# Message sums spread over PSUM quadrants, ScalarE round copies moved between the key comparisons, and gather issue on the Pool queue

A Trainium2 kernel in raw Bass, reviewed for correctness before it was run.

## The reference

~~~python
import numpy as np
import jax
import jax.numpy as jnp
def _softmax(x, axis=-1):
    return jax.nn.softmax(x, axis=axis)
def _gelu(x):
    return jax.nn.gelu(x, approximate=True)
def _silu(x):
    return jax.nn.silu(x)
def _sigmoid(x):
    return jax.nn.sigmoid(x)
def _layernorm(x, axis=-1, eps=1e-05):
    m = jnp.mean(x, axis=axis, keepdims=True)
    v = jnp.var(x, axis=axis, keepdims=True)
    return (x - m) / jnp.sqrt(v + eps)
def _scatter_add(tgt, idx, src, axis=0):
    return tgt.at[idx].add(src)
def _segment_sum(src, seg, n):
    return jax.ops.segment_sum(src, seg, n)
kernel_name = 'mk_gnn_preln_d1_gnn_r8_5a7bb6'
def setup_inputs(seed: int=0):
    np.random.seed(seed)
    _w = jnp.asarray
    def _rec_inputs():
        import jax
        import jax.numpy as jnp
        _gk = jax.random.key(seed)
        x = 0.0001712 + 1 * jax.random.normal(jax.random.fold_in(_gk, 1), (12500, 16), jnp.float32)
        src = jax.random.randint(jax.random.fold_in(_gk, 2), (400000,), 0, 12500, jnp.int32)
        dst = jax.random.randint(jax.random.fold_in(_gk, 3), (400000,), 0, 12500, jnp.int32)
        _o = jnp.argsort(dst, stable=True)
        src = src[_o]
        dst = dst[_o]
        edge_attr_8 = 0.000714719 + 1.00021 * jax.random.normal(jax.random.fold_in(_gk, 11), (400000, 8), jnp.float32)
        return (x, src, dst, edge_attr_8)
    x, src, dst, edge_attr_8 = _rec_inputs()
    def _L0_gnn_setup():
        import jax, jax.numpy as jnp
        import numpy as np
        N_NODES = 6250
        N_EDGES = 50000
        D = 16
        E_FEAT = 8
        N_LAYERS = 3
        BN_EPS = 1e-05
        def _nnconv(x, src, dst, edge_attr, ew, eb, rw, rb):
            W = (edge_attr @ ew + eb).reshape(edge_attr.shape[0], x.shape[1], rw.shape[1])
            xj = x[src]
            msg = jnp.einsum('ei,eio->eo', xj, W)
            agg = jax.ops.segment_sum(msg, dst, num_segments=x.shape[0])
            return agg + x @ rw + rb
        def _batchnorm(x, gamma, beta):
            mean = jnp.mean(x, axis=0)
            var = jnp.mean(jnp.square(x - mean), axis=0)
            return (x - mean) * jax.lax.rsqrt(var + BN_EPS) * gamma + beta
        key = jax.random.key(seed)
        ks = jax.random.split(key, 12)
        x = jax.random.normal(ks[0], (N_NODES, D), dtype=jnp.float32)
        edge_index = jax.random.randint(ks[1], (2, N_EDGES), 0, N_NODES, dtype=jnp.int64)
        edge_attr = jax.random.normal(ks[2], (N_EDGES, E_FEAT), dtype=jnp.float32)
        s = 0.1
        edge_w = jax.random.normal(ks[3], (N_LAYERS, E_FEAT, D * D), dtype=jnp.float32) * s
        edge_b = jax.random.normal(ks[4], (N_LAYERS, D * D), dtype=jnp.float32) * s
        root_w = jax.random.normal(ks[5], (N_LAYERS, D, D), dtype=jnp.float32) * s
        root_b = jax.random.normal(ks[6], (N_LAYERS, D), dtype=jnp.float32) * s
        bn_gamma = jnp.ones((N_LAYERS - 1, D), dtype=jnp.float32)
        bn_beta = jnp.zeros((N_LAYERS - 1, D), dtype=jnp.float32)
        pred_w = jax.random.normal(ks[7], (D, D), dtype=jnp.float32) * s
        pred_b = jax.random.normal(ks[8], (D,), dtype=jnp.float32) * s
        return {'x': x, 'edge_index': edge_index, 'edge_attr': edge_attr, 'edge_w': edge_w, 'edge_b': edge_b, 'root_w': root_w, 'root_b': root_b, 'bn_gamma': bn_gamma, 'bn_beta': bn_beta, 'pred_w': pred_w, 'pred_b': pred_b}
    _L0_gnn_all = _L0_gnn_setup()
    _L0_gnn_in = {k: v for k, v in _L0_gnn_all.items() if k in ('edge_w', 'edge_b', 'root_w', 'root_b', 'bn_gamma', 'bn_beta', 'pred_w', 'pred_b')}
    del _L0_gnn_all
    return {'x': x, 'src': src, 'dst': dst, 'edge_attr_8': edge_attr_8, 'L0_gnn_edge_w': _L0_gnn_in['edge_w'], 'L0_gnn_edge_b': _L0_gnn_in['edge_b'], 'L0_gnn_root_w': _L0_gnn_in['root_w'], 'L0_gnn_root_b': _L0_gnn_in['root_b'], 'L0_gnn_bn_gamma': _L0_gnn_in['bn_gamma'], 'L0_gnn_bn_beta': _L0_gnn_in['bn_beta'], 'L0_gnn_pred_w': _L0_gnn_in['pred_w'], 'L0_gnn_pred_b': _L0_gnn_in['pred_b']}
def reference(x, src, dst, edge_attr_8, L0_gnn_edge_w, L0_gnn_edge_b, L0_gnn_root_w, L0_gnn_root_b, L0_gnn_bn_gamma, L0_gnn_bn_beta, L0_gnn_pred_w, L0_gnn_pred_b):
    import jax
    import jax.numpy as jnp
    def _L0_gnn_ref(x, edge_index, edge_attr, edge_w, edge_b, root_w, root_b, bn_gamma, bn_beta, pred_w, pred_b):
        import jax, jax.numpy as jnp
        import numpy as np
        N_NODES = 6250
        N_EDGES = 50000
        D = 16
        E_FEAT = 8
        N_LAYERS = 3
        BN_EPS = 1e-05
        def _nnconv(x, src, dst, edge_attr, ew, eb, rw, rb):
            W = (edge_attr @ ew + eb).reshape(edge_attr.shape[0], x.shape[1], rw.shape[1])
            xj = x[src]
            msg = jnp.einsum('ei,eio->eo', xj, W)
            agg = jax.ops.segment_sum(msg, dst, num_segments=x.shape[0])
            return agg + x @ rw + rb
        def _batchnorm(x, gamma, beta):
            mean = jnp.mean(x, axis=0)
            var = jnp.mean(jnp.square(x - mean), axis=0)
            return (x - mean) * jax.lax.rsqrt(var + BN_EPS) * gamma + beta
        src, dst = (edge_index[0], edge_index[1])
        h = x
        for i in range(N_LAYERS - 1):
            h = _nnconv(h, src, dst, edge_attr, edge_w[i], edge_b[i], root_w[i], root_b[i])
            h = _batchnorm(h, bn_gamma[i], bn_beta[i])
            h = jax.nn.relu(h)
        h = _nnconv(h, src, dst, edge_attr, edge_w[-1], edge_b[-1], root_w[-1], root_b[-1])
        h = jax.nn.relu(h)
        return h @ pred_w + pred_b
    edge_index = jnp.stack([src, dst])
    h = jnp.maximum(_layernorm(x, axis=-1), 0.0)
    x = x + _L0_gnn_ref(h, edge_index, edge_attr_8, L0_gnn_edge_w, L0_gnn_edge_b, L0_gnn_root_w, L0_gnn_root_b, L0_gnn_bn_gamma, L0_gnn_bn_beta, L0_gnn_pred_w, L0_gnn_pred_b)
    return x
_drawn_inputs = setup_inputs
def setup_inputs(seed=0):
    import zlib
    import numpy as np
    out = dict(_drawn_inputs(seed))
    spreads = {'L0_gnn_bn_gamma': (1.0, 0.2), 'L0_gnn_bn_beta': (0.0, 0.1)}
    factors = {'L0_gnn_root_b': 7.314}
    for name, (base, spread) in spreads.items():
        noise = np.random.default_rng([zlib.crc32(name.encode()), seed]).standard_normal(out[name].shape)
        drawn = base * np.exp(spread * noise) if base else spread * noise
        out[name] = jnp.asarray(drawn.astype(out[name].dtype))
    for name, factor in factors.items():
        out[name] = (out[name] * factor).astype(out[name].dtype)
    return out
~~~

## The kernel before

This version passed the check below.

Parts that the change does not touch are left out, as marked.

~~~python
from contextlib import ExitStack
import concourse.bass as bass
from concourse import mybir
P = 128
ALU = mybir.AluOpType
ACT = mybir.ActivationFunctionType
AX_X = mybir.AxisListType.X
F32 = mybir.dt.float32
F32R = mybir.dt.float32r
I16 = mybir.dt.int16
I32 = mybir.dt.int32
U8 = mybir.dt.uint8
TILES = 25
RUN = 5
BLOCKS = TILES // RUN
PICKED = 10
FETCHED = TILES - PICKED
FOLD = 4
FOLD_BITS = 2
BANKS = 4
SLOTS = 5
PAIR = 2
GANG = 4
SPAN = 100
SHIFTS = 4
QUAD = 4
PARTS = (slice(0, 5), slice(5, 10))
HALF = 5
KEYS = 3
TURNS = 3
BREATH = 7
TRIPLE = 3
WIN = 32
FAR_WIN = 112
NODE_P = 125
ROOM = 4
SUB = 4
EPS = 1e-5
CREDIT = SLOTS
def gnn_kernel(nc, x, src, dst, edge_attr, edge_w, edge_b, root_w, root_b, gamma, beta, pred_w, pred_b, out):
    N, D = x.shape
    E, F = edge_attr.shape
    L = edge_w.shape[0]
    FD = F * D
    GE = P * TILES
    G = E // GE
    BODIES = G // SLOTS
    PER = N // NODE_P
    CHUNKS = PER // SUB
    CN = NODE_P * SUB
    NB = G * BLOCKS
    R = -(-NB // GANG)
    QROUNDS = QUAD * BLOCKS // GANG
    FAR = -(-N // FAR_WIN)
    assert E == G * GE and G == BODIES * SLOTS and FD == P and D * (F + 1) <= 512
    assert GANG * WIN == P and QROUNDS * SPAN <= 512 and FETCHED % RUN == PICKED % RUN == 0 and NB == BLOCKS * G
    assert N == NODE_P * PER and PER == CHUNKS * SUB and CHUNKS % SLOTS == 0 and CN <= 512
    FINE = -(-N // (P * FOLD))
    SELW = FINE * D
    assert SELW <= 512
    table = nc.dram_tensor("node_table", [N, D], F32, kind="Internal").ap()
    keys = nc.dram_tensor("edge_keys", [G * PICKED, P], I16, kind="Internal").ap()
# ... lines 63 to 65 left out
    with ExitStack() as ctx:
        def sb(name, shape, dt=F32):
            return ctx.enter_context(nc.sbuf_tensor(name, shape, dt))
        def ps(name, shape):
            return ctx.enter_context(nc.psum_tensor(name, shape, F32))
        def sem(name):
            return ctx.enter_context(nc.semaphore(name))
        idx = [sb(f"idx{u}", [P, FETCHED], I32) for u in range(SLOTS)]
        ea = [sb(f"ea{u}", [P, TILES, F]) for u in range(SLOTS)]
        WIDTH = D + FD
        TAKEN = slice(FETCHED, TILES)
# ... lines 77 to 95 left out
        NODES = FOLD * SELW
# ... lines 97 to 104 left out
        GP = G * PICKED
        USED = max(PER * D, NODES)
# ... lines 107 to 129 left out
        rb_all = sb("rb_all", [D, L])
        w_now = sb("w_now", [P, D])
        eb_now = sb("eb_now", [D, D])
        rw_now = sb("rw_now", [D, D])
        gam = sb("gam", [D, L - 1])
# ... lines 135 to 144 left out
        z = [sb(f"z{i}", [P, D + FD]) for i in range(PAIR)]
        zT = sb("zT", [P, QROUNDS, SPAN])
        zxT = sb("zxT", [D, QROUNDS, SPAN])
        low_c = sb("low_c", [G, BLOCKS])
        ones = sb("ones", [P, P])
# ... lines 150 to 155 left out
        bn_m = sb("bn_m", [D, 2])
        bn_d = sb("bn_d", [D, 1])
        bn_r = sb("bn_r", [D, 1])
        bn_a = sb("bn_a", [D, 1])
        bn_t = sb("bn_t", [D, 1])
        bn_b = sb("bn_b", [D, 1])
        bn_diag = sb("bn_diag", [D, 2 * D])
        far_idx, far_ea, far_rel = (
            distance[i][:].rearrange("p a b -> p (a b)").bitcast(dt)[:, 0:n]
            for i, dt, n in ((0, I32, RUN), (1, F32, RUN * F), (2, F32, RUN)))
        far_ea = far_ea.rearrange("p (j f) -> p j f", f=F)
        far_hot = spread[:].rearrange("p a b c -> p (a b c)")[:, 0:RUN * FAR_WIN].rearrange("p (j w) -> p j w", w=FAR_WIN)
        far_z = z[0][0:FAR_WIN, :]
        far_zT = sb("far_zT", [P, FAR_WIN])
        far_zxT = sb("far_zxT", [D, FAR_WIN])
        far_col = sb("far_col", [P, 1])
        far_col_i = sb("far_col_i", [P, 1], I32)
        bank = [ps(f"bank{i}", [P, 512]) for i in range(8)]
        QUADS = -(-G // QUAD)
        p_z = [bank[i][:, 0:D + FD] for i in range(PAIR)]
        p_zT, p_zxT = bank[2][:, 0:SPAN], bank[2][0:D, SPAN:2 * SPAN]
        p_agg = bank[2][0:D, 0:QROUNDS * SPAN].rearrange("d (q w) -> d q w", w=SPAN)
        p_far, p_far_agg = bank[0][0:FAR_WIN, 0:D + FD], bank[1][0:D, 0:FAR_WIN]
        p_farT, p_farxT = bank[2][:, 0:FAR_WIN], bank[2][0:D, FAR_WIN:2 * FAR_WIN]
        p_sel = [bank[3 + i][:, 0:SELW] for i in range(BANKS)]
        p_t = [bank[i][0:NODE_P, 0:SUB * D].rearrange("p (m d) -> p m d", d=D) for i in range(TURNS)]
        WIDE = TILES * F
        assert PAIR * WIDE + FAR_WIN <= 512
        p_ea = [bank[7][:, i * WIDE:(i + 1) * WIDE].rearrange("p (j f) -> p j f", f=F) for i in range(PAIR)]
        p_col = bank[7][:, PAIR * WIDE:PAIR * WIDE + FAR_WIN]
        p_norm = bank[6][0:NODE_P, 0:2 * D]
        p_r = [bank[i][0:D, 0:CN].rearrange("d (m p) -> d m p", m=SUB) for i in range(TURNS, 2 * TURNS)]
        s_const = sem("const_loaded")
        s_dst = sem("dst_loaded")
        s_iota = sem("iota_done")
        s_v = sem("vector_step")
        s_base = sem("base_step")
        s_baseT = sem("base_step_of_tensor")
        s_flag = sem("flag_ready")
        s_ident = sem("ident_ready")
        s_var = sem("variance_ready")
        s_std = sem("std_ready")
        s_rows = sem("rows_ready")
# ... lines 199 to 271 left out
        def quad_rounds(q):
            return range(q * QROUNDS, min((q + 1) * QROUNDS, R))
        def landed(eng, layer, g):
            eng.wait_ge(s_gath[g % SLOTS], (layer * BODIES + g // SLOTS + 1) * 16 * FETCHED)
        def ends_quad(g):
# ... lines 277 to 283 left out
        def _(sp):
# ... lines 285 to 291 left out
            sp.dma_start(pw[:], pred_w).then_inc(s_const, 16)
            sp.dma_start(pb[:], pred_b[None, :].to_broadcast([NODE_P, D])).then_inc(s_const, 16)
            def write_table(layer):
                sp.wait_ge(s_rows, layer + 1)
# ... lines 296 to 300 left out
                for k in range(FOLD):
                    count = len(range(k, whole, FOLD))
                    sp.dma_start(nodes_raw[:, k, 0:count, :], by_block[:, k::FOLD, :]).then_inc(s_nload, 16)
                sp.dma_start(nodes_raw[0:N - whole * P, whole % FOLD, whole // FOLD, :],
                             table[whole * P:N, :]).then_inc(s_nload, 16)
# ... lines 306 to 325 left out
            AHEAD = 2
            def load_others(layer):
# ... lines 328 to 333 left out
                far = farthest(sp)
                with sp.If(far > WIN - 1):
                    load_far(layer)
                sp.sem_inc(s_mark, 1)
# ... lines 338 to 358 left out
        def _(pool):
            pool.iota(col_i[:], [[1, P]], base=0, channel_multiplier=0).then_inc(s_iota, 1)
            pool.iota(row_i[:], [[0, 1]], base=0, channel_multiplier=1).then_inc(s_iota, 1)
            for k in range(FOLD):
                pool.iota(low_id_i[:, k:k + 1], [[0, 1]], base=k * P, channel_multiplier=1).then_inc(s_iota, 1)
            def gather_far(layer):
                with pool.Fori(0, NB) as n:
                    pool.wait_ge(s_fload, (layer * NB + n) * 32 + 32)
                    apart(pool)
                    for j in range(RUN):
                        pool.indirect_dma_start(
                            out=x_far[:, j, 0:D], out_offset=None, in_=table[:, :],
                            in_offset=bass.IndirectOffsetOnAxis(ap=far_idx[:, j:j + 1], axis=0),
                        ).then_inc(s_fgath, 16)
            def gather(layer):
                pool.wait_ge(s_table, layer * 16 + 16)
                apart(pool)
                for b in range(BODIES):
                    for u in range(SLOTS):
                        pool.wait_ge(s_idx[u], (layer * BODIES + b) * 32 + 32)
                        pool.wait_ge(s_seg, layer * G + b * SLOTS + (u + 1))
                        apart(pool)
                        for j in range(FETCHED):
                            if j == BREATH and b * SLOTS + u:
                                landed(pool, layer, b * SLOTS + u - 1)
                            pool.indirect_dma_start(
                                out=xg[u][:, j, :], out_offset=None, in_=table[:, :],
                                in_offset=bass.IndirectOffsetOnAxis(ap=idx[u][:, j:j + 1], axis=0),
                            ).then_inc(s_gath[u], 16)
                far = farthest(pool)
                with pool.If(far > WIN - 1):
                    gather_far(layer)
                pool.sem_inc(s_mark, 1)
            for layer in range(L):
                gather(layer)
        @block.vector
        def _(dve):
            steps = [0]
            def step(ins):
                steps[0] += 1
                ins.then_inc(s_v, 1)
                dve.wait_ge(s_v, steps[0])
            dve.sem_inc(s_dist, 1)
            for _ in range(2 * CREDIT):
                dve.sem_inc(s_low, 1)
            for _ in range(PICKED):
# ... lines 405 to 407 left out
            for _ in range(CREDIT):
                dve.sem_inc(s_prod, 1)
                dve.sem_inc(s_add, 1)
                dve.sem_inc(s_node, 1)
            dve.wait_ge(s_iota, 2 + FOLD)
            nc.vector.tensor_scalar(low_id[:], low_id_i[:], -1.0, None, ALU.mult)
            nc.vector.memset(one[:], 1.0)
            nc.vector.tensor_copy(col[:], col_i[:])
            nc.vector.memset(eps[:], EPS)
            nc.vector.memset(agg[:, N:N + FAR_WIN], 0.0)
            nc.vector.memset(base_f[:, NB:R * GANG], float(-(1 << 14)))
            step(nc.vector.tensor_copy(row[:], row_i[:]))
            nc.vector.tensor_copy(p_col, col[:, 0:FAR_WIN]).then_inc(s_col, 1)
            nc.vector.tensor_scalar(ident[:], col[:], row[:, 0:1], None, ALU.is_equal).then_inc(s_ident, 1)
            dve.wait_ge(s_x, 16)
            step(nc.vector.tensor_reduce(ln_m[:], x_nm, AX_X, ALU.add))
            step(nc.vector.tensor_scalar(ln_m[:], ln_m[:], 1.0 / D, None, ALU.mult))
            ln_mb = ln_m[:].unsqueeze(2).to_broadcast([NODE_P, PER, D])
            step(nc.vector.tensor_tensor(rows, x_nm, ln_mb, ALU.subtract))
            squares = (spread[0:NODE_P, :, :, :].rearrange("p a b c -> p (a b c)")[:, 0:PER * D]
                       .rearrange("p (m d) -> p m d", d=D))
            step(nc.vector.tensor_tensor(squares, rows, rows, ALU.mult))
            nc.vector.tensor_reduce(ln_v[:], squares, AX_X, ALU.add).then_inc(s_var, 1)
            dve.wait_ge(s_std, 1)
            step(nc.vector.reciprocal(ln_r[:], ln_v[:]))
            ln_rb = ln_r[:].unsqueeze(2).to_broadcast([NODE_P, PER, D])
            step(nc.vector.tensor_tensor(rows, rows, ln_rb, ALU.mult))
            clear_tail()
            nc.vector.tensor_scalar(rows, rows, 0.0, None, ALU.max).then_inc(s_rows, 1)
            dve.wait_ge(s_src, 32)
            step(nc.vector.tensor_scalar(src_int, src_pick, 7 + FOLD_BITS, None, ALU.logical_shift_right))
# ... lines 439 to 441 left out
            for c in range(PICKED):
                dve.wait_ge(s_keyT, c + 1)
                nc.vector.tensor_copy(key16[:, c, :], bank[c % 2][0:G, 0:P]).then_inc(s_key16, 1)
            dve.wait_ge(s_dst, 32)
            step(nc.vector.tensor_copy(dst_at, dst_at.bitcast(I32)))
# ... lines 447 to 453 left out
            for c in range(BLOCKS):
                last = nc.vector.tensor_scalar(low_d[:, c * G:(c + 1) * G], ident[0:G, 0:G], low_c[:, c:c + 1], None,
                                               ALU.mult)
            last.then_inc(s_base, 1)
            dve.wait_ge(s_baseT, 2)
            nc.vector.tensor_copy(base_f[:, 0:GANG * G], bank[1][:, 0:GANG * G])
# ... lines 460 to 484 left out
            def root_sums(layer):
                for c, u, n in node_chunks(dve, layer * 2 * CHUNKS):
                    dve.wait_ge(s_root, n + (1 + CREDIT))
                    nc.vector.tensor_scalar(run_of(c), p_r[u % TURNS], rb_all[:, bass.ds(layer, 1)], None,
                                            ALU.add).then_inc(s_node, 1)
                dve.wait_ge(s_node, (layer * 2 + 1) * CHUNKS + CREDIT)
                apart(dve)
            def segments_far(layer):
                with dve.Fori(0, NB) as n:
# ... lines 494 to 496 left out
                    nc.vector.tensor_scalar(far_rel, dst_rel[:, bass.ds(n, 1), :].rearrange("p n j -> p (n j)"),
                                            float(FAR_WIN - WIN), None, ALU.add).then_inc(s_fv, 1)
                    nc.vector.tensor_scalar(far_col[:], base_f[:, bass.ds(n, 1)], float(WIN - FAR_WIN), None,
                                            ALU.add).then_inc(s_fv, 1)
                    dve.wait_ge(s_fload, m0 * 32 + 32)
                    dve.wait_ge(s_fgath, m0 * (16 * RUN) + 16 * RUN)
                    products(x_far, x_far[:, :, 0:D], far_ea).then_inc(s_fprod, 1)
                    with dve.Fori(0, FAR) as w:
                        m = m0 * FAR + w
                        dve.wait_ge(s_fv, done + w * 3 + 2)
                        nc.vector.tensor_scalar(far_rel, far_rel, -float(FAR_WIN), None, ALU.add).then_inc(s_fv, 1)
                        nc.vector.tensor_scalar(far_col[:], far_col[:], float(FAR_WIN), float(N), ALU.add,
                                                ALU.min).then_inc(s_fv, 1)
                        dve.wait_ge(s_fv, done + w * 3 + 4)
                        onehots(far_hot, far_rel).then_inc(s_fhot, 1)
# ... lines 512 to 516 left out
                        dve.wait_ge(s_fmm, m + 1)
                        nc.vector.tensor_tensor(here, here, p_far_agg, ALU.add).then_inc(s_fadd, 1)
                        dve.wait_ge(s_fadd, m + 1)
                        apart(dve)
# ... lines 521 to 546 left out
            def set_masks(layer, b, u):
# ... lines 548 to 550 left out
                nc.vector.tensor_tensor(
                    mask[k % PAIR][:], p_col[:, 0:FINE].unsqueeze(1).to_broadcast([P, PICKED, FINE]),
                    fine[:, g * PICKED:(g + 1) * PICKED].unsqueeze(2).to_broadcast([P, PICKED, FINE]),
                    ALU.is_equal).then_inc(s_mask, 1)
            def take_picks(layer, b, u, half):
                k = layer * G + b * SLOTS + u
                t0, t1 = PARTS[half].start, PARTS[half].stop
                dve.wait_ge(s_mask, k + 1)
                dve.wait_ge(s_xg, k * 2 + half)
                for t in range(t0, t1):
                    dve.wait_ge(s_pick, k * PICKED + t + (1 + PICKED))
# ... lines 562 to 566 left out
                nc.vector.tensor_reduce(xg[u % SLOTS][:, FETCHED + t0:FETCHED + t1, :],
                                        spread[:, 0:t1 - t0, :, :], AX_X, ALU.add).then_inc(s_xg, 1)
            def multiply_picked(layer, b, u):
                k = layer * G + b * SLOTS + u
# ... lines 571 to 573 left out
                products(xw[k % TRIPLE][:, TAKEN, :], xg[u][:, TAKEN, :], p_ea[k % PAIR][:, TAKEN, :])
            def multiply_fetched(layer, b, u):
                k = layer * G + b * SLOTS + u
                landed(dve, layer, b * SLOTS + u)
                here = slice(0, FETCHED)
                products(xw[k % TRIPLE][:, here, :], xg[u][:, here, :],
                         p_ea[k % PAIR][:, here, :]).then_inc(s_prod, 1)
            def set_merges(layer, g):
                for r in rounds_of(g):
                    n = layer * R + r
                    if n >= SHIFTS:
                        dve.wait_ge(s_T, n - SHIFTS + 1)
                    nc.vector.tensor_scalar(merge[r % SHIFTS][:], p_col[:, 0:SPAN], slide[:, r:r + 1], None,
                                            ALU.is_equal).then_inc(s_merge, 1)
            def add_quad(layer, q):
                rounds = quad_rounds(q)
                bases = [dve.value_load(base_i[0:1, r:r + 1], min_val=0, max_val=N - 1) for r in rounds]
                dve.wait_ge(s_mm, layer * QUADS + q + 1)
                for r, base in zip(rounds, bases):
                    here = agg[:, bass.ds(base, SPAN)]
                    dve.wait_ge(s_add, layer * R + r + CREDIT)
                    nc.vector.tensor_tensor(here, here, p_agg[:, r % QROUNDS, :], ALU.add).then_inc(s_add, 1)
            def copy_features(layer, b, u):
                body = layer * BODIES + b + u // SLOTS
                k = layer * G + b * SLOTS + u
                u = u % SLOTS
                dve.wait_ge(s_idx[u], body * 32 + 32)
                dve.wait_ge(s_prod, k + CREDIT - 1)
                nc.vector.tensor_copy(p_ea[k % PAIR], ea[u][:]).then_inc(s_ea, 1)
            def segments(layer):
                copy_features(layer, 0, 0)
                set_masks(layer, 0, 0)
                set_masks(layer, 0, 1)
                take_picks(layer, 0, 0, 0)
                take_picks(layer, 0, 0, 1)
                for b, first, last in bodies(dve):
                    for u in range(SLOTS):
                        another = not (last and u == SLOTS - 1)
                        g = b * SLOTS + u
                        multiply_picked(layer, b, u)
                        multiply_fetched(layer, b, u)
                        set_merges(layer, g)
                        if another:
# ... lines 617 to 619 left out
                            take_picks(layer, b, u + 1, 1)
                        if not (last and u >= SLOTS - 2):
                            set_masks(layer, b, u + 2)
                        if g and ends_quad(g - 1):
                            add_quad(layer, (g - 1) // QUAD)
                add_quad(layer, QUADS - 1)
                dve.wait_ge(s_add, layer * R + (R + CREDIT))
                apart(dve)
                far = farthest(dve)
                with dve.If(far > WIN - 1):
                    segments_far(layer)
                dve.sem_inc(s_mark, 1)
# ... lines 632 to 637 left out
            BN_STEPS = 6
            for layer in range(L - 1):
# ... lines 640 to 670 left out
                assert taken[0] == BN_STEPS
                nc.vector.tensor_scalar(rows, rows, 0.0, None, ALU.max).then_inc(s_rows, 1)
                compare_targets(layer + 1, 0, 0)
                root_sums(layer + 1)
# ... lines 675 to 678 left out
            for c, u, n in node_chunks(dve, (2 * L - 1) * CHUNKS):
                dve.wait_ge(s_root, n + (1 + CREDIT))
                nc.vector.tensor_tensor(rows[:, bass.ds(c * SUB, SUB), :], p_t[u % TURNS],
                                        x_nm[:, bass.ds(c * SUB, SUB), :], ALU.add).then_inc(s_node, 1)
            dve.wait_ge(s_node, 2 * L * CHUNKS + CREDIT)
            nc.vector.tensor_tensor(rows, rows, pb[:].unsqueeze(1).to_broadcast([NODE_P, PER, D]),
                                    ALU.add).then_inc(s_rows, 1)
        @block.scalar
        def _(act):
# ... lines 688 to 712 left out
            normed(0)
            def copy_rounds(layer, g):
                for r in rounds_of(g):
                    n = layer * R + r
                    act.wait_ge(s_seg, layer * G + g + (1 + CREDIT))
                    if n >= PAIR:
                        act.wait_ge(s_T, n - PAIR + 1)
                    nc.scalar.activation(z[r % PAIR][:], p_z[r % PAIR], ACT.Copy).then_inc(s_z, 1)
            def copy_transposed(layer, g):
                for r in rounds_of(g):
                    if r % QROUNDS == 0 and layer + r:
                        act.wait_ge(s_mm, layer * QUADS + r // QROUNDS)
                    act.wait_ge(s_T, layer * R + r + 1)
                    nc.scalar.activation(zT[:, r % QROUNDS, :], p_zT, ACT.Copy)
                    nc.scalar.activation(zxT[:, r % QROUNDS, :], p_zxT, ACT.Copy).then_inc(s_zT, 1)
            def copy_segments_far(layer):
                with act.Fori(0, NB) as n:
                    with act.Fori(0, FAR) as w:
                        m = (layer * NB + n) * FAR + w
                        act.wait_ge(s_fseg, m + 1)
                        nc.scalar.activation(far_z, p_far, ACT.Copy).then_inc(s_fz, 1)
                        act.wait_ge(s_fT, m + 1)
                        nc.scalar.activation(far_zT[:], p_farT, ACT.Copy)
                        nc.scalar.activation(far_zxT[:], p_farxT, ACT.Copy).then_inc(s_fzT, 1)
            def compare_keys(layer, b, u, half):
                body = layer * BODIES + b + u // SLOTS
                k = layer * G + b * SLOTS + u
                u = u % SLOTS
                tiles = PARTS[half]
                act.wait_ge(s_key[u], body * 16 + 16)
                act.wait_ge(s_pick, k * PICKED + tiles.stop)
                before = k * (4 * FOLD) + half * 2 * FOLD
                act.wait_ge(s_dist, before + 1)
                for f in range(FOLD):
                    nc.scalar.activation(distance[f][:, 0:tiles.stop - tiles.start, :], key[u % KEYS][:, tiles, :], ACT.Abs,
                                         bias=low_id[:, f:f + 1]).then_inc(s_dist, 1)
                for f in range(FOLD):
                    act.wait_ge(s_dist, before + f + 2)
                    nc.scalar.activation(low_hot[:, f, tiles, :], distance[f][:, 0:tiles.stop - tiles.start, :], ACT.Relu,
                                                bias=one[:], scale=-1.0).then_inc(s_dist, 1)
                act.wait_ge(s_dist, before + 2 * FOLD + 1)
                act.sem_inc(s_low, 1)
            def copy_picked_rows(layer, b, u):
                k = layer * G + b * SLOTS + u
                act.wait_ge(s_xg, k * 2 + 2)
                act.wait_ge(s_seg, k + CREDIT - 2)
                nc.scalar.activation(xw[k % TRIPLE][:, TAKEN, 0:D], xg[u][:, TAKEN, :], ACT.Copy).then_inc(s_xc, 1)
            def copy_fetched_rows(layer, b, u):
                k = layer * G + b * SLOTS + u
                landed(act, layer, b * SLOTS + u)
                nc.scalar.activation(xw[k % TRIPLE][:, 0:FETCHED, 0:D], xg[u][:, 0:FETCHED, :],
                                     ACT.Copy).then_inc(s_xc, 1)
            def copy_segments(layer):
                for u, half in ((0, 0), (0, 1), (1, 0), (1, 1)):
                    compare_keys(layer, 0, u, half)
                for b, first, last in bodies(act):
                    for u in range(SLOTS):
                        g = b * SLOTS + u
                        if g:
                            copy_rounds(layer, g - 1)
                        copy_picked_rows(layer, b, u)
                        copy_fetched_rows(layer, b, u)
                        if g:
                            copy_transposed(layer, g - 1)
                        if not (last and u >= SLOTS - 2):
                            compare_keys(layer, b, u + 2, 0)
                            compare_keys(layer, b, u + 2, 1)
                copy_rounds(layer, G - 1)
                copy_transposed(layer, G - 1)
                far = farthest(act)
                with act.If(far > WIN - 1):
                    copy_segments_far(layer)
                act.sem_inc(s_mark, 1)
            for layer in range(L - 1):
                copy_segments(layer)
                for c, u, n in node_chunks(act, (layer * 2 + 1) * CHUNKS):
                    act.wait_ge(s_root, n + (1 + CREDIT))
                    nc.scalar.activation(rows[:, bass.ds(c * SUB, SUB), :], p_t[u % TURNS], ACT.Copy).then_inc(s_node, 1)
                act.wait_ge(s_var, layer + 2)
                nc.scalar.activation(bn_d[:], bn_m[:, 1:2], ACT.Sqrt, bias=eps[0:D, :]).then_inc(s_std, 1)
                act.wait_ge(s_bn, layer + 1)
                normed(layer * 2 + 2, bias=bn_b[:], scale=bn_a[:])
            copy_segments(L - 1)
            act.wait_ge(s_bn, L)
            normed(2 * L - 1, chunk=chunk_of)
        @block.tensor
        def _(pe):
            for _ in range(PICKED):
                pe.sem_inc(s_pick, 1)
# ... lines 802 to 807 left out
            for c in range(PICKED):
                if c >= 2:
                    pe.wait_ge(s_key16, c - 1)
                nc.tensor.transpose(bank[c % 2][0:G, 0:P], flat[:, c * G:(c + 1) * G], ident[:]).then_inc(s_keyT, 1)
            def find_bases():
                pe.wait_ge(s_key16, PICKED)
                pe.wait_ge(s_base, 1)
                for c in range(BLOCKS):
                    to = bank[0][0:G, c * P:(c + 1) * P] if c < GANG else bank[2][0:G, 0:P]
                    last = nc.tensor.transpose(to, low_p[:, c * G:(c + 1) * G], ident[:])
                last.then_inc(s_baseT, 1)
                pe.wait_ge(s_base, 2)
                nc.tensor.matmul(bank[1][:, 0:GANG * G], ones[0:G, :], low_d[:, 0:GANG * G], start=True, stop=True)
                nc.tensor.matmul(bank[2][:, P:P + G], ones[0:G, :], low_d[:, GANG * G:NB], start=True,
                                 stop=True).then_inc(s_baseT, 1)
                pe.wait_ge(s_base, 3)
                nc.tensor.transpose(bank[0][0:1, 0:P], far_p[:], ident[:]).then_inc(s_baseT, 1)
            for cb in range(CHUNKS // SLOTS):
                if cb == CHUNKS // SLOTS - 2:
                    find_bases()
                for u in range(SLOTS):
# ... lines 829 to 831 left out
                    for m in range(SUB):
                        last = nc.tensor.transpose(p_r[u % TURNS][:, m, :], stage[u][:, m, :],
                                                   ident[0:NODE_P, 0:NODE_P])
                    last.then_inc(s_chT, 1)
            pe.wait_ge(s_first, CHUNKS)
            def root_products(layer):
                pe.wait_ge(s_w, layer + 1)
                apart(pe)
                for c, u, n in node_chunks(pe, layer * 2 * CHUNKS):
                    pe.wait_ge(s_hT, layer * CHUNKS + c + 1)
                    pe.wait_ge(s_node, n + (CREDIT - 1))
                    apart(pe)
                    nc.tensor.matmul(p_r[u % TURNS], rw_now[:], hT[u][:], start=True, stop=True).then_inc(s_root, 1)
            root_products(0)
            def sum_tiles(g, buf, onehots):
                for j in range(RUN):
                    for a in range(BLOCKS):
                        n, t = g * BLOCKS + a, a * RUN + j
                        c = n % GANG
                        done = nc.tensor.matmul(p_z[n // GANG % PAIR][c * WIN:(c + 1) * WIN, :], onehots[:, t, :],
                                                buf[:, t, :], start=j == 0, stop=j == RUN - 1)
                return done
            def segment_sums_far(layer):
                with pe.Fori(0, NB) as n:
                    pe.wait_ge(s_fprod, layer * NB + n + 1)
                    apart(pe)
                    with pe.Fori(0, FAR) as w:
                        m = (layer * NB + n) * FAR + w
                        pe.wait_ge(s_fhot, m + 1)
                        for j in range(RUN):
                            last = nc.tensor.matmul(p_far, far_hot[:, j, :], x_far[:, j, :], start=j == 0,
                                                    stop=j == RUN - 1)
                        last.then_inc(s_fseg, 1)
                        pe.wait_ge(s_fz, m + 1)
                        nc.tensor.transpose(p_farT, far_z[:, D:D + FD], ident[0:FAR_WIN, 0:FAR_WIN])
                        nc.tensor.transpose(p_farxT, far_z[:, 0:D], ident[0:FAR_WIN, 0:FAR_WIN]).then_inc(s_fT, 1)
                        pe.wait_ge(s_fzT, m + 1)
                        nc.tensor.matmul(p_far_agg, w_now[:], far_zT[:], start=True, stop=False)
                        nc.tensor.matmul(p_far_agg, eb_now[:], far_zxT[:], start=False, stop=True).then_inc(s_fmm, 1)
            def pick(layer, b, u, t):
                k = layer * G + b * SLOTS + u
                for half, tiles in enumerate(PARTS):
                    if t == tiles.start:
                        pe.wait_ge(s_low, k * 2 + (half + 1 + 2 * CREDIT))
                before = t - BANKS if t >= BANKS else max(range(t, PICKED, BANKS)) - PICKED
                pe.wait_ge(s_taken, k * PICKED + (before + 1 + PICKED))
                for f in range(FOLD):
                    for i in (1, 0):
                        last = nc.tensor.matmul(
                            p_sel[t % BANKS], low_hot[:, f, t, :],
                            nodes[i][:, f, :, :].rearrange("p d f -> p (d f)"),
                            start=(f, i) == (0, 1), stop=(f, i) == (FOLD - 1, 0))
                last.then_inc(s_pick, 1)
            def transpose_round(layer, r):
                n = layer * R + r
                pe.wait_ge(s_z, n + 1)
                pe.wait_ge(s_merge, n + 1)
                if n:
                    pe.wait_ge(s_zT, n)
                pe.wait_ge(s_add, layer * R + r - r % QROUNDS + CREDIT)
                nc.tensor.matmul(p_zT, z[r % PAIR][:, D:D + FD], merge[r % SHIFTS][:], start=True, stop=True)
                nc.tensor.matmul(p_zxT, z[r % PAIR][:, 0:D], merge[r % SHIFTS][:], start=True, stop=True).then_inc(s_T, 1)
            def messages_of(layer, q):
                rounds = quad_rounds(q)
                count = len(rounds)
                pe.wait_ge(s_zT, layer * R + rounds[-1] + 1)
                to = p_agg[:, 0:count, :].rearrange("d q w -> d (q w)")
                nc.tensor.matmul(to, w_now[:], zT[:, 0:count, :].rearrange("p q w -> p (q w)"), start=True, stop=False)
                nc.tensor.matmul(to, eb_now[:], zxT[:, 0:count, :].rearrange("d q w -> d (q w)"),
                                 start=False, stop=True).then_inc(s_mm, 1)
            def segment_sums(layer):
                pe.wait_ge(s_nodes, layer + 1)
                apart(pe)
                pe.wait_ge(s_node, (layer * 2 + 1) * CHUNKS + CREDIT)
                apart(pe)
                for t in range(PICKED):
                    pick(layer, 0, 0, t)
                for b, first, last in bodies(pe):
                    for u in range(SLOTS):
                        g = b * SLOTS + u
                        k = layer * G + g
                        ended = list(rounds_of(g - 1)) if g else []
                        for t in range(PICKED):
                            if not (last and u == SLOTS - 1):
                                pick(layer, b, u + 1, t)
                            if t in (1, 3) and t // 2 < len(ended):
                                transpose_round(layer, ended[t // 2])
                            if t == 7 and ended and ends_quad(g - 1):
                                messages_of(layer, (g - 1) // QUAD)
                        pe.wait_ge(s_hot, k + 1)
                        pe.wait_ge(s_xc, 2 * k + 2)
                        pe.wait_ge(s_prod, k + (1 + CREDIT))
                        behind = layer * R + ((g + 1) * BLOCKS - 1) // GANG - 1
                        if behind > 0:
                            pe.wait_ge(s_z, behind)
# ... lines 927 to 930 left out
                far = farthest(pe)
                with pe.If(far > WIN - 1):
                    segment_sums_far(layer)
                pe.sem_inc(s_mark, 1)
            for layer in range(L - 1):
                segment_sums(layer)
                pe.wait_ge(s_sum, layer + 1)
                for c, u, n in node_chunks(pe, (layer * 2 + 1) * CHUNKS):
                    pe.wait_ge(s_node, n + (CREDIT - 1))
                    apart(pe)
                    for m in range(SUB):
                        last = nc.tensor.transpose(p_t[u % TURNS][:, m, :], chunk_of(c)[:, m, :], ident[0:D, 0:D])
                    last.then_inc(s_root, 1)
                pe.wait_ge(s_diag, layer + 1)
                apart(pe)
                nc.tensor.matmul(p_norm, ones[0:D, 0:NODE_P], bn_diag[:], start=True, stop=True).then_inc(s_norm, 1)
                root_products(layer + 1)
            segment_sums(L - 1)
            for c, u, n in node_chunks(pe, (2 * L - 1) * CHUNKS):
# ... lines 950 to 952 left out
                for m in range(SUB):
                    last = nc.tensor.matmul(p_t[u % TURNS][:, m, :], hT[u][:, m, :], pw[:], start=True, stop=True)
                last.then_inc(s_root, 1)
def kernel(**inputs):
    import numpy as _np
# ... lines 958 to 969 left out
    for name, a in laid.items():
        a = _np.ascontiguousarray(a)
        arrays[f"in_{name}"] = a
        args.append(nc.dram_tensor(f"in_{name}", a.shape, _mybir.dt.from_np(a.dtype), kind="ExternalInput").ap())
    o = nc.dram_tensor("out_x", w["x"].shape, _mybir.dt.float32, kind="ExternalOutput").ap()
# ... lines 975 to 978 left out
~~~

## The change

The edge-message product now writes each of a quad's five rounds to its own place in bank 2, four of them in different 32-partition quadrants, so that small matmuls can share the array by column tile. VectorE adds each round from its quadrant into `agg`. ScalarE copies the finished segment sums of set `g` out of PSUM between the Abs and Relu halves of a key comparison, instead of at the start of the next set. Pool issues its gathers without pausing for the previous set to land, still held back by the free slots of `xg`.

~~~diff
--- before.py
+++ after.py
@@ -27,9 +27,8 @@
 PARTS = (slice(0, 5), slice(5, 10))
 HALF = 5
 KEYS = 3
 TURNS = 3
-BREATH = 7
 TRIPLE = 3
 WIN = 32
 FAR_WIN = 112
 NODE_P = 125
@@ -173,9 +172,10 @@
         bank = [ps(f"bank{i}", [P, 512]) for i in range(8)]
         QUADS = -(-G // QUAD)
         p_z = [bank[i][:, 0:D + FD] for i in range(PAIR)]
         p_zT, p_zxT = bank[2][:, 0:SPAN], bank[2][0:D, SPAN:2 * SPAN]
-        p_agg = bank[2][0:D, 0:QROUNDS * SPAN].rearrange("d (q w) -> d q w", w=SPAN)
+        p_agg = [bank[2][q % GANG * WIN:q % GANG * WIN + D, q // GANG * SPAN:(q // GANG + 1) * SPAN]
+                 for q in range(QROUNDS)]
         p_far, p_far_agg = bank[0][0:FAR_WIN, 0:D + FD], bank[1][0:D, 0:FAR_WIN]
         p_farT, p_farxT = bank[2][:, 0:FAR_WIN], bank[2][0:D, FAR_WIN:2 * FAR_WIN]
         p_sel = [bank[3 + i][:, 0:SELW] for i in range(BANKS)]
         p_t = [bank[i][0:NODE_P, 0:SUB * D].rearrange("p (m d) -> p m d", d=D) for i in range(TURNS)]
@@ -378,10 +378,8 @@
                         pool.wait_ge(s_idx[u], (layer * BODIES + b) * 32 + 32)
                         pool.wait_ge(s_seg, layer * G + b * SLOTS + (u + 1))
                         apart(pool)
                         for j in range(FETCHED):
-                            if j == BREATH and b * SLOTS + u:
-                                landed(pool, layer, b * SLOTS + u - 1)
                             pool.indirect_dma_start(
                                 out=xg[u][:, j, :], out_offset=None, in_=table[:, :],
                                 in_offset=bass.IndirectOffsetOnAxis(ap=idx[u][:, j:j + 1], axis=0),
                             ).then_inc(s_gath[u], 16)
@@ -591,9 +589,9 @@
                 dve.wait_ge(s_mm, layer * QUADS + q + 1)
                 for r, base in zip(rounds, bases):
                     here = agg[:, bass.ds(base, SPAN)]
                     dve.wait_ge(s_add, layer * R + r + CREDIT)
-                    nc.vector.tensor_tensor(here, here, p_agg[:, r % QROUNDS, :], ALU.add).then_inc(s_add, 1)
+                    nc.vector.tensor_tensor(here, here, p_agg[r % QROUNDS], ALU.add).then_inc(s_add, 1)
             def copy_features(layer, b, u):
                 body = layer * BODIES + b + u // SLOTS
                 k = layer * G + b * SLOTS + u
                 u = u % SLOTS
@@ -733,9 +731,9 @@
                         nc.scalar.activation(far_z, p_far, ACT.Copy).then_inc(s_fz, 1)
                         act.wait_ge(s_fT, m + 1)
                         nc.scalar.activation(far_zT[:], p_farT, ACT.Copy)
                         nc.scalar.activation(far_zxT[:], p_farxT, ACT.Copy).then_inc(s_fzT, 1)
-            def compare_keys(layer, b, u, half):
+            def compare_keys(layer, b, u, half, between=None):
                 body = layer * BODIES + b + u // SLOTS
                 k = layer * G + b * SLOTS + u
                 u = u % SLOTS
                 tiles = PARTS[half]
@@ -745,8 +743,10 @@
                 act.wait_ge(s_dist, before + 1)
                 for f in range(FOLD):
                     nc.scalar.activation(distance[f][:, 0:tiles.stop - tiles.start, :], key[u % KEYS][:, tiles, :], ACT.Abs,
                                          bias=low_id[:, f:f + 1]).then_inc(s_dist, 1)
+                if between is not None:
+                    copy_rounds(layer, between)
                 for f in range(FOLD):
                     act.wait_ge(s_dist, before + f + 2)
                     nc.scalar.activation(low_hot[:, f, tiles, :], distance[f][:, 0:tiles.stop - tiles.start, :], ACT.Relu,
                                                 bias=one[:], scale=-1.0).then_inc(s_dist, 1)
@@ -767,18 +767,17 @@
                     compare_keys(layer, 0, u, half)
                 for b, first, last in bodies(act):
                     for u in range(SLOTS):
                         g = b * SLOTS + u
-                        if g:
-                            copy_rounds(layer, g - 1)
                         copy_picked_rows(layer, b, u)
                         copy_fetched_rows(layer, b, u)
                         if g:
                             copy_transposed(layer, g - 1)
                         if not (last and u >= SLOTS - 2):
                             compare_keys(layer, b, u + 2, 0)
-                            compare_keys(layer, b, u + 2, 1)
-                copy_rounds(layer, G - 1)
+                            compare_keys(layer, b, u + 2, 1, between=g)
+                        else:
+                            copy_rounds(layer, g)
                 copy_transposed(layer, G - 1)
                 far = farthest(act)
                 with act.If(far > WIN - 1):
                     copy_segments_far(layer)
@@ -894,12 +893,15 @@
             def messages_of(layer, q):
                 rounds = quad_rounds(q)
                 count = len(rounds)
                 pe.wait_ge(s_zT, layer * R + rounds[-1] + 1)
-                to = p_agg[:, 0:count, :].rearrange("d q w -> d (q w)")
-                nc.tensor.matmul(to, w_now[:], zT[:, 0:count, :].rearrange("p q w -> p (q w)"), start=True, stop=False)
-                nc.tensor.matmul(to, eb_now[:], zxT[:, 0:count, :].rearrange("d q w -> d (q w)"),
-                                 start=False, stop=True).then_inc(s_mm, 1)
+                for first in range(0, count, GANG):
+                    some = range(first, min(first + GANG, count))
+                    for q in some:
+                        nc.tensor.matmul(p_agg[q], w_now[:], zT[:, q, :], start=True, stop=False)
+                    for q in some:
+                        last = nc.tensor.matmul(p_agg[q], eb_now[:], zxT[:, q, :], start=False, stop=True)
+                last.then_inc(s_mm, 1)
             def segment_sums(layer):
                 pe.wait_ge(s_nodes, layer + 1)
                 apart(pe)
                 pe.wait_ge(s_node, (layer * 2 + 1) * CHUNKS + CREDIT)
~~~

## The check

The check is the build for the chip, then a run in the instruction-level simulator with its race detector on. The run must end, and the outputs must be finite and agree with the reference within bounds. The ways it can end:

A. it passes
B. a data race: two accesses to the same memory (SBUF, PSUM or DRAM) that nothing orders, a PSUM bank conflict among them
C. a semaphore race: a wait that different increments can meet, or an increment or clear that is not ordered with a wait and can change what the wait sees
D. deadlock or hang: instructions wait on each other for ever, whether the build finds the cycle, the simulator stops, or the run times out
E. NaN or inf turns up in an output or on the way
F. wrong values: finite, but they differ from the reference by more than the check allows
G. a read of memory that was never written or still holds another tile's data, or an access out of bounds
H. the build refuses the kernel: no space, an operand or instruction that the hardware rules do not allow, or a check of the builder such as low-precision accumulation
I. the chip stops the program with an error

## The review, before the run

Sizes: G=125, R=157, QROUNDS=5, QUADS=32.

**`p_agg` layout.** Rounds 0 to 3 go to partitions 0, 32, 64 and 96 (16 each), columns 0:100. Round 4 goes to partitions 0:16, columns 100:200. No two overlap. The last quad has two rounds (155, 156), so `some` is `range(0, 2)` and `last` is bound. Reusing the name `q` is harmless, because `rounds` is computed first.

**Written bits.** Four groups are open at once in bank 2, one per quadrant. The Trainium skill's "PSUM — Partial Sum Buffer" makes the cleared region one bank by the quadrants written, so they are independent. `sum_tiles` already interleaves `start=j == 0` groups this way. Round 4's `start=True` clears quadrant 0's bits only after round 0 has had its `stop=True` matmul, and the data stays.

**Bank 2 ordering.**
- `messages_of` waits `s_zT` for the quad's last round, so ScalarE has finished `p_zT` and `p_zxT`.
- VectorE waits `s_mm`, which is raised by the last matmul, and matmuls complete in order.
- The next quad's `transpose_round` waits `s_add` at `layer * R + r - r % QROUNDS + CREDIT`, so every add of earlier quads is done.
- `zT` is rewritten only after the `s_mm` wait in `copy_transposed`.

**Operand rules.** `tensor_tensor(here, here, p_agg[r % QROUNDS], ...)` now reads SBUF from partition 0 and PSUM from partition 32, 64 or 96. The refusal described in the Trainium skill's "VectorE: DVE Perf Modes" compares SBUF inputs only. Here there is one SBUF and one PSUM input, at legal quadrant starts. Outputs of M=16 at 32j are ordinary column tiles. `eb_now` with K=16 stays on row tile 0. This is the place that deserves the least trust, as the visible code has no earlier mixed-quadrant add.

**`copy_rounds(g)` moved into set g.** It waits for `s_seg` of g. Before that sum, TensorE needs:
- the picks of g+1, whose `s_low` ScalarE raised in its iteration g-1;
- the transposes of g-1, whose `s_z` also came in iteration g-1;
- `s_zT` for g-1, from `copy_transposed(layer, g - 1)`, which comes earlier in iteration g;
- `s_xc` at 2k+2, from the two row copies earlier in iteration g;
- `s_prod` and `s_hot`, from VectorE, which needs nothing later from ScalarE.

No cycle results. Of TensorE, the key comparison of g+2 needs only the picks of g+1, which precede the sum of g.

**Bank reuse of `p_z`.** `behind` asks for rounds up to (5g+4)//4 - 2. For g mod 4 = 0, 1, 2, 3 that round ended in g-1, whose copy now comes even earlier. `z[r % PAIR]` is still guarded by `s_T` at n-1, and that transpose precedes the sum of g.

**Ends of the loop.** `between=g` with g=0 passes the `is not None` test. Sets 0 to 122 copy inside the comparison; 123 and 124 take the `else`. Each round is copied once and in order, and `copy_transposed(layer, G - 1)` still follows. `s_dist` counts are unchanged, and the inserted copies touch neither `distance` nor `low_hot`.

**Pool without the pause.** `s_seg >= layer*G + g + 1` with five credits means the sum of g-5 is done. That sum waited for `s_prod` and `s_xc`, hence for both readers of `xg[u]` and for both `landed` waits. One set per slot semaphore is therefore in flight, and each wait is for the full 16*15. At most 75 gathers are outstanding. At eight row descriptors and one completion per engine that is 675 per engine, against about 1,024 if 16 KiB per partition serves one engine's ring of 16-byte descriptors. The table rewrite follows `s_rows`, after VectorE has seen every gather land.

**Numerics.** Same products, same fp32 sums, same order of the two terms. Every element read from `p_agg` has been written.

A 0.83, B 0.04, C 0.01, D 0.03, E 0.005, F 0.025, G 0.01, H 0.045, I 0.005.

Forecast: A.

## The result

The version passed the check. It also gave the right result on a Trainium2 chip.

## Which parts matter

Each of these was run through the same check:

- the change without its part at lines 31 to 31 (from `BREATH = 7`) of the kernel before: passed the check

## Why

The version passed the check and gave the right result on the chip. The orderings below are read from the printed code; only the pass and the chip result come from runs.

**Four groups open in bank 2.** In `messages_of` the `start=True` matmuls of up to four rounds come first, and the `start=False` matmuls follow. A `start=True` clears written bits over the bank in the quadrants it writes. Rounds 0 to 3 sit at partitions 0, 32, 64 and 96, so no start touches another's bits.

Round 4 shares quadrant 0 with round 0, at columns 100:200. It is safe because of `for first in range(0, count, GANG)`. The eight matmuls of rounds 0 to 3 are issued before round 4's start, and round 0's data survives the clearing of bits.

One loop of five starts followed by five stops would have broken this. On a chip, round 4's start would clear round 0's bits, and round 0's `eb_now` product would overwrite its `w_now` product: finite, wrong sums. Not run.

**Bank 2 between engines.**
- `p_zT`, `p_zxT` and `p_agg` overlap in this bank.
- TensorE writes messages only after `pe.wait_ge(s_zT, layer * R + rounds[-1] + 1)`, when ScalarE has read the last transposed round.
- VectorE adds after `s_mm`, which the last matmul of all raises.
- The next quad's first transpose waits for `layer * R + r - r % QROUNDS + CREDIT` on `s_add`, so all earlier adds are done.
- Raising `s_mm` inside the first batch of four would have let VectorE read round 4 too early. Not run.

**The moved `copy_rounds`.** In iteration g, for g up to 122, ScalarE now waits for the sum of g in the middle of `compare_keys` for g+2; for 123 and 124 it waits after `copy_transposed`.
- In TensorE's order, the picks of g+1 and the transposes of g-1 precede the sum of g.
- The keys for those picks were compared in ScalarE's iteration g-1, and the rounds of g-1 were copied there too.
- In iteration g, both row copies and `copy_transposed(layer, g - 1)` stand before the comparisons.
- So nothing the sum of g needs from ScalarE lies behind that wait.
- Placing the copy before `copy_transposed(layer, g - 1)` would have closed a cycle at the first quad's end. ScalarE would wait for the sum of g. TensorE, earlier in its own order, would wait for `s_zT`: in `transpose_round` for the second round of g-1, and after that in `messages_of`. Not run.

The test `if between is not None` matters as well: with plain truth, g=0 would be skipped. Set 0 completes round 0, so its copy and its `s_z` would be missing.

**Gathers without the pause.** Pool waits for `layer * G + b * SLOTS + (u + 1)` on `s_seg`. Five credits are counted in, as `copy_rounds` shows with `(1 + CREDIT)`, so the sum of g-5 is done. That sum waited for `s_prod` and `s_xc`, and both come after `landed` for g-5. The readers of `xg[u]` have finished, and one set at a time counts on `s_gath[u]`. For `xg[u]` and `s_gath[u]` the removed wait was therefore not needed; it limited how many gathers were in flight. The code that reloads `idx[u]` is left out of the print. With a sixth credit this wait would have allowed two sets on one slot. Not run.

**What is not settled.** The run with the part at line 31 left out keeps only a constant that nothing uses any more, so it tells nothing of the other parts. Neither the spread of `p_agg`, nor the moved copy, nor the removed pause was run alone. Whether the `far` branch was taken is not shown.

## On a chip

A simulator pass leaves open whether up to 75 gathers in flight fit the descriptor space of the Pool queue; the Trainium skill's "Debugging Trainium Hangs" lists too many descriptors for that carveout as a cause of hangs. The right result on the chip shows that the load which arose in that run held; how many gathers were in flight there, and the margin, are not shown.

## The review in hindsight

The forecast of A was right. The step that decided it for bank 2 was "Round 4's `start=True` clears quadrant 0's bits only after round 0 has had its `stop=True` matmul", which takes the one pair of rounds that shares a quadrant and reads their order from the batching loop.

For the hang risk, the list of what TensorE needs before the sum of g, each item from ScalarE placed in its iteration g-1 or earlier in iteration g, closed the question for ScalarE's own part. The item on `s_prod` and `s_hot` was stated without a derivation, and some of VectorE's waits are left out of the print. For Pool, the step from `s_seg` through `s_prod` and `s_xc` to `landed` showed that the removed wait was not needed for `xg` or `s_gath`.

One argument was weaker than the rest: the ring size of "about 1,024" rests on an assumed split of the carveout, which the review marks with "if". The place it trusted least, the add with PSUM input at partitions 32, 64 or 96 and SBUF operands at 0, turned out to be accepted.

## What to carry to other kernels

When accumulation groups are spread over PSUM quadrants, find any two that share a bank and a quadrant, and, where the second begins with `start=True`, check that its first matmul comes after the first group's last. When a wait moves to another place in an engine's program, list what the awaited work needs from that same engine, directly or through another engine, and check that each item stands earlier in its order. When a pacing wait is removed, check that the remaining wait still covers every reader of the buffer and keeps one set of DMAs on each semaphore, and check the number of DMAs then in flight against the queue's descriptor space.
